# A change to a kernel

A Trainium2 kernel in Tile. Each change is traced through the code before it is run; then its result is given, and at the end why.

## The inputs

From the reference program:

~~~python
kernel_name = 'mk_cond_seq_d1_seqx_r2_a43de0'
~~~

The reference program's inputs, by name, type and shape:

~~~text
x: float32 [16, 512, 512]
cond_1024: float32 [16, 512]
mask_BxSxSx11_ik0: int32 [16, 512, 512, 11]
L0_cond_W_self: float32 [512, 1024]
L0_cond_b_self: float32 [512]
L0_cond_w_bias: float32 [11]
L0_cond_b_bias: float32 []
L0_cond_Wq: float32 [2, 512, 512]
L0_cond_bq: float32 [2, 512]
L0_cond_Wk: float32 [2, 512, 512]
L0_cond_bk: float32 [2, 512]
L0_cond_Wout: float32 [2, 16, 32, 512]
L0_cond_bout: float32 [2, 512]
~~~

## The kernel

This version passes the check below. Parts that the changes do not touch are left out, as marked.

~~~python
from contextlib import ExitStack
import concourse.bass as bass
import concourse.tile as tile
from concourse import mybir
from concourse._compat import with_exitstack
F32 = mybir.dt.float32
I32 = mybir.dt.int32
AF = mybir.ActivationFunctionType
ALU = mybir.AluOpType
AX = mybir.AxisListType
P = 128
NEG = -9000000000000000.0
@with_exitstack
def gat_kernel(
    ctx: ExitStack,
    tc: tile.TileContext,
    xT,
    xn,
    xkvT,
    qT,
    adj,
    wsT,
# ... lines 23 to 33 left out
):
    nc = tc.nc
    B, F, N = xT.shape
    NG, L = adj.shape[3], adj.shape[4]
    H, DH = 16, 32
    C = F // P
    HL = P // DH
    NT = N // P
    BM = B * NG
    S = 2 * NG
    W = H * S
    ND = NG - 1
    WD = H * 2 * ND
    R = P // HL
    HN = (N - NG) // 2
    SCALE = float(1.0 / DH**0.5)
    PSUM = bass.MemoryType.PSUM
    DRAM = bass.MemoryType.DRAM
    const = ctx.enter_context(tc.tile_pool(name="const", bufs=1))
    dram = ctx.enter_context(tc.tile_pool(name="dram", bufs=1, space=DRAM))
    load = ctx.enter_context(tc.tile_pool(name="load", bufs=2))
    sfp = ctx.enter_context(tc.tile_pool(name="sfp", bufs=3))
    msk = ctx.enter_context(tc.tile_pool(name="msk", bufs=2))
    ps_s = ctx.enter_context(tc.tile_pool(name="ps_s", bufs=2, space=PSUM))
    acc = {}
    def bank(name, at=None):
        tag = {} if at is None else {"bufs": 1}
        return acc["pool"].tile([P, 512], F32, tag="acc" if at is None else f"acc{at}", name=name, **tag)
    ctx.enter_context(tc.manual_schedule())
    ws_v = const.tile([P, C, F], F32, name="ws_v")
    ws_s = const.tile([P, 4, 2, F // 2], F32, name="ws_s")
    qw = const.tile([P, C, B], F32, name="qw")
    bo = const.tile([P, C], F32, name="bo")
    wb_sb = const.tile([P, L], F32, name="wb_sb")
    bb_sb = const.tile([P, 1], F32, name="bb_sb")
    kvn = const.tile([P, C, BM], F32, name="kvn")
    g0 = const.tile([P, C, WD], F32, name="g0")
    zero = const.tile([P, HL * 2 * DH], F32, name="zero")
    cq_d = dram.tile([B, H, 2, NG], F32, name="cq_d")
    vw_d = dram.tile([2, C, BM, P], F32, name="vw_d")
    bd_d = dram.tile([C, B, 32, HL, 2, DH], F32, name="bd_d")
    g_d = dram.tile([C * C, P, B - 2, WD // C], F32, name="g_d")
    g1_d = dram.tile([C * C, P, WD // C], F32, name="g1_d")
    nz_d = dram.tile([B, N], F32, name="nz_d")
    xs, xns, rss, adjs, nzs, sfs, cqs, gs, vds = {}, {}, {}, {}, {}, {}, {}, {}, {}
    adds, fulls, wts, outs, held, sf_ps, conds, prods = {}, {}, {}, [], [None] * 3, {}, {}, {}
    sums, parts, us, done = {}, {}, {}, {}
    def behind(one, other):
        if other is not None:
            info = mybir.DependencyInfo(mybir.DependencyClass.Sync, mybir.DependencyReason.DATA)
            tc.add_manual_dep(one.ins, other.ins.name, info, reason="loads in turn")
    def load_x(b, ks=range(C), ins=None):
        if ks[0] == 0:
            xs[b] = load.tile([P, C, N], F32, tag="x", name=f"x{b}", bufs=3)
        at = slice(ks[0], ks[-1] + 1)
        behind(nc.sync.dma_start(xs[b][:, at], xT[b].rearrange("(c p) n -> p c n", p=P)[:, at]), ins)
    def load_xn(b, h, ins=None):
        t = xns[b, h] = load.tile([P, 2, F], F32, tag="xn", name=f"xn{b}_{h}")
        behind(nc.sync.dma_start(t, xn[b].rearrange("(p j) f -> p j f", j=4)[:, 2 * h : 2 * h + 2]), ins)
    def load_adj(b, h, ins=None):
        t = adjs[b, h] = load.tile([P, 2, S * L], I32, tag="adj", name=f"adj{b}_{h}", bufs=3)
        a = adj[b, h * 2 * P : (h + 1) * 2 * P].rearrange("(t p) d m l -> p t (d m l)", p=P)
        behind(nc.sync.dma_start(t, a), ins)
    def load_cq(b):
        cqs[b] = load.tile([P, HL, S], F32, tag="cq", name=f"cq{b}")
        for a in range(HL):
            nc.sync.dma_start(
                cqs[b][bass.ts(a, R)].rearrange("p h m -> p (h m)"),
                cq_d[b : b + 1, bass.ts(a, HL)].rearrange("b h d m -> b (h d m)").partition_broadcast(R),
            )
    def load_keys(b, ks=range(C), ins=None):
        if ks[0] == 0:
            gs[b] = gp.tile([P, C, WD], F32, tag="g", name=f"g{b}")
        src = g1_d if b == 1 else g_d[:, :, b - 2]
        at = slice(C * ks[0], C * (ks[-1] + 1))
        to = gs[b].rearrange("p c (a w) -> p (c a) w", a=C)[:, at]
        behind(nc.sync.dma_start(to, src.rearrange("x p w -> p x w")[:, at]), ins)
    def load_values(b):
        vds[b] = gp.tile([P, HL, 2, DH], F32, tag="vd", name=f"vd{b}", bufs=1)
        for c in range(C):
            nc.sync.dma_start(
                vds[b][bass.ts(c, 32)].rearrange("p e i g -> p (e i g)"), bd_d[c, b].rearrange("r e i g -> r (e i g)")
            )
    def clear_blocks(zero):
        nc.sync.dma_start(
            bd_d.rearrange("c b r e i g -> (c b r) (e i g)").rearrange("(n p) w -> p n w", p=P),
            zero.unsqueeze(1).to_broadcast([P, C * B * 32 // P, HL * 2 * DH]),
        )
    def blocks():
        bb = bd_d.rearrange("c b r e i g -> (c b) r e i g")
        vv = vw_d.rearrange("d c (b m) (e g) -> d (c b) m e g", m=NG, e=HL)
        for e in range(HL):
            for i in range(2):
                j = (e * S) // 32 + i
                for d in range(2):
                    lo = max(e * S + d * NG, 32 * j)
                    hi = min(e * S + (d + 1) * NG, 32 * j + 32)
                    if lo < hi:
                        m, r = lo - e * S - d * NG, lo - 32 * j
                        nc.sync.dma_start(bb[:, r : r + hi - lo, e, i], vv[d, :, m : m + hi - lo, e])
    def row_sum(b, j):
        if j == 0:
            rss[b] = msk.tile([P, 4], F32, tag="rs", name=f"rs{b}")
        t = xns[b, j // 2]
        nc.scalar.activation(t[:, j % 2], t[:, j % 2], AF.Identity, accum_out=rss[b][:, j : j + 1])
    def row_mask(b, queue=nc.sync):
        t = msk.tile([P, 4], F32, tag="nz4", name=f"nz4_{b}")
        nc.gpsimd.tensor_scalar(t, rss[b], 0.0, 0.0, ALU.is_equal, ALU.is_equal)
        queue.dma_start(nz_d[b].rearrange("(p j) -> p j", j=4), t)
    def load_nz(b, ins=None):
        nzs[b] = load.tile([P, N], F32, tag="nz", name=f"nz{b}")
        behind(nc.sync.dma_start(nzs[b], nz_d[b : b + 1].partition_broadcast(P)), ins)
    def row_sums(b):
        t = rss[b] = load.tile([P, 2, F], F32, tag="xn", name=f"rx{b}")[:, 0]
        nc.gpsimd.tensor_add(t, xs[b][:, 0], xs[b][:, 1])
        for k in range(2, C):
            nc.gpsimd.tensor_add(t, t, xs[b][:, k])
    def row_flags(b):
        ps = bank(f"ps_nz{b}")
        nc.tensor.matmul(ps[:, :N], ones, rss[b], start=True, stop=True)
        nzs[b] = load.tile([P, N], F32, tag="nz", name=f"nz{b}")
        nc.vector.tensor_scalar(nzs[b], ps[:, :N], 0.0, None, ALU.not_equal)
    def self_feat(b, f, h, parts=((0, range(C)), (1, range(C)))):
        lo, hi = max(NG, h * N // 2), (h + 1) * N // 2
        for i, ks in parts:
            if (i, ks[0]) == (0, 0):
                if (f, h) == (0, 0):
                    new_self(b)
                held[0] = bank(f"ps_sf{b}_{f}{h}", 3 if (f, h) == (1, 1) else None)
            for k in ks:
                for a in range(HL):
                    nc.tensor.matmul(
                        held[0][bass.ts(a, R), i * N // 2 : i * N // 2 + hi - lo],
                        ws_v[:, k, bass.ds((2 * f + i) * P + a * R, R)], xs[b][:, k, lo:hi],
                        start=(k == 0), stop=(k == C - 1),
                    )
            if (i, ks[-1]) == (1, C - 1):
                sf_ps[b, f, h] = held[0]
    def self_copy(b, f, h):
        lo, hi = max(NG, h * N // 2), (h + 1) * N // 2
        ps = sf_ps.pop((b, f, h))
        for i in range(2):
            nc.vector.scalar_tensor_tensor(
                sfs[b][:, 2 * f + i, lo:hi], nzs[b][:, lo:hi], qw[:, 2 * f + i, b : b + 1],
                ps[:, i * N // 2 : i * N // 2 + hi - lo], ALU.mult, ALU.add,
            )
    def weight_sums():
        (a11, a12), (a21, a22) = [[ws_v[:, 2 * j : 2 * j + 2, bass.ts(i, F // 2)] for j in range(2)] for i in range(2)]
        s1, s2, s3, s4 = (ws_s[:, i] for i in range(4))
        nc.gpsimd.tensor_add(s1, a21, a22)
        nc.gpsimd.tensor_sub(s2, s1, a11)
        nc.gpsimd.tensor_sub(s3, a11, a21)
        nc.gpsimd.tensor_sub(s4, a12, s2)
    def half(l):
        return slice(NG + l * HN, NG + (l + 1) * HN)
    def x_block(b, j, l):
        return xs[b][:, 2 * j : 2 * j + 2, half(l)]
    def x_sum(b, n):
        t = sums[b, n] = xsum.tile([P, 2, HN], F32, tag=f"t{n}", name=f"t{b}_{n}")
        one, two = {
            1: lambda: (x_block(b, 0, 1), x_block(b, 0, 0)),
            2: lambda: (x_block(b, 1, 1), sums[b, 1]),
            3: lambda: (x_block(b, 1, 1), x_block(b, 0, 1)),
            4: lambda: (x_block(b, 1, 0), sums[b, 2]),
        }[n]()
        nc.gpsimd.tensor_sub(t, one, two)
    def product(b, n):
# ... lines 201 to 210 left out
        if n == 1:
            parts[b, "a"] = [bank(f"ps_a{b}_{i}", i) for i in range(2)]
        if n == 2:
            parts[b, "d"] = bank(f"ps_d{b}", 2)
        if n == 5:
            parts[b, "c"] = bank(f"ps_c{b}", 3)
        for i in range(2):
            for k in range(2):
                for a in range(HL):
                    at = i * P + a * R
                    if isinstance(w, tuple):
                        lhs = ws_v[:, 2 * w[1] + k, bass.ds(w[0] * F // 2 + at, R)]
                    else:
                        lhs = ws_s[:, w, k, bass.ds(at, R)]
                    if n in (2, 3, 5):
                        to = parts[b, "d" if n == 2 else "c"][bass.ts(a, R), bass.ts(i, HN)]
                        start = k == 0 if n == 2 else (n, i, k) == (5, 0, 0)
                        stop = k == 1 if n == 2 else (n, i, k) == (3, 1, 1)
                    else:
                        to = parts[b, "a"][i][bass.ts(a, R), :HN]
                        start, stop = (n, k) == (1, 0), (n, k) == (4, 1)
                    nc.tensor.matmul(to, lhs, x[:, k], start=start, stop=stop, skip_group_check=n != 2)
    def partial(b, n, f, l, to=None):
        if to is None:
            to = us[b, n] = xsum.tile([P, 2, HN], F32, tag=f"u{n}", name=f"u{b}_{n}")
        for i in range(2):
            done["partial"] = nc.vector.scalar_tensor_tensor(
                to[:, i], nzs[b][:, half(l)], qw[:, 2 * f + i, b : b + 1], parts[b, "a"][i][:, :HN],
                ALU.mult, ALU.add,
            )
    def block(b, f, l):
        return sfs[b][:, 2 * f : 2 * f + 2, half(l)]
    def joined(b, n, key, f, l):
        nc.vector.tensor_add(
            block(b, f, l), parts[b, key][:, : 2 * HN].rearrange("p (i n) -> p i n", i=2), us.pop((b, n))
        )
    def new_self(b):
        sfs[b] = sfp.tile([P, C, N], F32, tag="sf", name=f"sf{b}")
        nc.scalar.copy(sfs[b][:, :, :NG], kvn[:, :, bass.ts(b, NG)])
    def mask_mul(b, h):
        a = adjs[b, h].rearrange("p t (m l) -> p (t m) l", l=L)
        p = prods[b, h] = (msk if h == 0 or b == 0 else xsum).tile(
            [P, 2 * S, L + 1], F32, tag="prod", name=f"prod{b}_{h}", bufs=1
        )
        if b == 0:
            nc.scalar.copy(p[:, :, :L], a)
            nc.gpsimd.tensor_mul(p[:, :, :L], p[:, :, :L], wb_sb.unsqueeze(1).to_broadcast([P, 2 * S, L]))
        else:
            for l in range(L):
                nc.scalar.activation(p[:, :, l], a[:, :, l], AF.Identity, scale=wb_sb[:, l : l + 1])
    def mask_count(b, h):
        a = adjs[b, h]
        cond = msk.tile([P, 2 * S], F32, tag="cond", name=f"cond{b}_{h}")
        nc.vector.tensor_reduce(cond, a.rearrange("p t (m l) -> p (t m) l", l=L), AX.X, ALU.add)
        nc.gpsimd.tensor_scalar(prods[b, h][:, :, L], cond, 0.0, NEG, ALU.is_le, ALU.mult)
    def mask_sum(b, h):
        add = conds[b, h] = msk.tile([P, 2 * S], F32, tag="add", name=f"add{b}_{h}")
        done["masks"] = nc.vector.tensor_reduce(add, prods.pop((b, h)), AX.X, ALU.add)
        adds[b, h] = msk.tile([P, 2, HL, S], F32, tag="both", name=f"both{b}_{h}")
    def mask_spread(b, h, quarters=range(4)):
        add = conds[b, h]
        for a in quarters:
            for g in range(HL):
                r = bass.ts(g, R)
                nc.scalar.copy(adds[b, h][bass.ts(a, R), :, g], add[r].rearrange("p (t m) -> p t m", t=2))
    def full_add(b, nt):
        f = fulls[b, nt] = msk.tile([P, H * S], F32, tag="full", name=f"full{b}_{nt}").rearrange(
            "p (g h m) -> p g h m", g=HL, m=S
        )
        shape = [P, HL, HL, S]
        nc.gpsimd.tensor_add(
            f, cqs[b].unsqueeze(1).to_broadcast(shape),
            adds[b, nt // 2][:, nt % 2].unsqueeze(2).to_broadcast(shape),
        )
    def scores(b, nt, g, bank, ks=range(C)):
        keys = gs[b].rearrange("p c (a w) -> p c a w", a=HL)
        whole = len(ks) == C
        for j in range(2):
            for k in ks:
                for a in range(HL):
                    nc.tensor.matmul(
                        bank[bass.ts(a, R), bass.ts(j, WD // HL)],
                        sfs[b][:, k, bass.ds(nt * P + (2 * g + j) * R, R)], keys[:, k, a],
                        start=(k == 0 and (whole or j == 0)), stop=(k == C - 1 and (whole or j == 1)),
                    )
    def softmax_view(f):
        return f.rearrange("p (a g) h (d m) -> p a (g h d) m", a=2, m=NG)
    full = [P, 2, H, NG]
    def weigh(b, nt, ps, between=None):
        f = softmax_view(fulls.pop((b, nt)))
        nc.vector.tensor_add(
            f[:, :, :, 1:], ps[:, :, : WD // 2].rearrange("p g (h m) -> p g h m", m=ND), f[:, :, :, 1:]
        )
        mx = ps[:, 0, WD // 2 : WD // 2 + 2 * H].rearrange("p (g h) -> p g h", g=2)
        nc.vector.tensor_reduce(mx, f, AX.X, ALU.max)
        if between is not None:
            between()
        s = soft.tile(full, F32, tag="s", name=f"s{b}_{nt}", bufs=3)
        nc.vector.tensor_sub(s, f, mx.unsqueeze(3).to_broadcast(full))
        return s
    def expo(s):
        sw = s.rearrange("p a h m -> p (a h m)")
        done["exp"] = nc.scalar.activation(sw, sw, AF.Exp)
    def weigh_half(b, nt, bank, s, a):
        f = softmax_view(fulls[b, nt])[:, a]
        nc.vector.tensor_add(
            f[:, :, 1:], bank[:, : WD // 2].rearrange("p (h m) -> p h m", m=ND), f[:, :, 1:]
        )
        mx = bank[:, WD // 2 : WD // 2 + H]
        nc.vector.tensor_reduce(mx, f, AX.X, ALU.max)
        nc.vector.tensor_sub(s[:, a], f, mx.unsqueeze(2).to_broadcast([P, H, NG]))
        nc.scalar.activation(s[:, a], s[:, a], AF.Exp)
    def normal_half(b, nt, s, a, engine):
        sm = soft.tile([P, H], F32, tag="smh", name=f"sm{b}_{nt}{a}")
        nc.vector.tensor_reduce(sm, s[:, a], AX.X, ALU.add)
        nc.vector.reciprocal(sm, sm)
        engine.tensor_mul(s[:, a], s[:, a], sm.unsqueeze(2).to_broadcast([P, H, NG]))
    def turn_half(b, nt, s, a):
        nc.vector.transpose(
            wts[b][:, nt, bass.ts(a, W // 2)], s[:, a].rearrange("p h m -> p (h m)")
        )
    def normal(b, nt, s):
        sm = soft.tile([P, 2, H], F32, tag="sm", name=f"sm{b}_{nt}")
        nc.vector.tensor_reduce(sm, s, AX.X, ALU.add)
        nc.vector.reciprocal(sm, sm)
        done["normal"] = nc.gpsimd.tensor_mul(s, s, sm.unsqueeze(3).to_broadcast(full))
    def turn(b, nt, s):
        if nt == 0:
            wts[b] = work.tile([P, NT, W], F32, tag="wt", name=f"wt{b}")
        nc.vector.transpose(wts[b][:, nt], s.rearrange("p a h m -> p (a h m)"))
    def attend(b, banks, tiles=slice(0, NT), start=True, stop=True):
        wt = wts[b][:, tiles].rearrange("p t (g w) -> p (t g) w", g=HL)
        for i in range(2):
            for e in range(HL):
                j = e * S // 32 + i
                for a in range(HL):
                    r = bass.ts(a, R)
                    nc.tensor.matmul(
                        banks[a][bass.ts(e, DH)].rearrange("p (t n) -> p t n", n=32),
                        vds[b][r, e, i], wt[r, :, bass.ts(j, 32)],
                        start=start and i == 0, stop=stop and i == 1,
                    )
    def finish(b, o, banks):
        for c in range(C):
            add = nc.vector.tensor_add(o[:, c], banks[c], sfs[b][:, c])
            if c == 0:
                done["add"] = add
        for c in range(C):
            relu = nc.scalar.activation(o[:, c], o[:, c], AF.Relu, bias=bo[:, c : c + 1])
            if c == 0:
                done["relu"] = relu
    def residual(b, c, o):
        nc.gpsimd.tensor_add(o[:, c], o[:, c], xs[b][:, c])
        outs.append((b, c, o))
    def store():
        for b, c, o in outs:
            nc.sync.dma_start(out[b, bass.ts(c, P)], o[:, c])
        outs.clear()
    with tc.tile_pool(name="setup", bufs=1) as sp, tc.tile_pool(name="ps_acc", bufs=4, space=PSUM) as acc["pool"]:
        wq_sb = sp.tile([P, 2, C, F], F32, name="wq_sb")
        wo_sb = sp.tile([P, 2, C, F], F32, name="wo_sb")
        khD = sp.tile([P, 2 * C, B * ND], F32, name="khD")
        kvT = sp.tile([P, C, BM], F32, name="kvT")
        q_sb = sp.tile([P, C, B], F32, name="q_sb")
        sel = sp.tile([P, B], F32, name="sel")
        bs_sb = sp.tile([P, C], F32, name="bs_sb")
        bk_sb = sp.tile([P, 2, C], F32, name="bk_sb")
        bq_sb = sp.tile([P, 2, C], F32, name="bq_sb")
        bo_sb = sp.tile([P, 2, C], F32, name="bo_sb")
        bqw = sp.tile([P, 2, C], F32, name="bqw")
        bqbd = sp.tile([P, 2, C, DH], F32, name="bqbd")
        ones = sp.tile([P, P], F32, name="ones")
        br_sb = sp.tile([P, F], F32, name="br_sb")
        ws_q = load.tile([P, C, F], F32, tag="x", name="ws_q", bufs=3)
        wk_sb = [sfp.tile([P, C, F], F32, tag="sf", name=f"wk{d}") for d in range(2)]
        with tc.tile_pool(name="setup_k", bufs=1) as sk:
            xkv = sk.tile([P, C, BM], F32, name="xkv")
            nzk = sk.tile([P, BM], F32, name="nzk")
            rsk = sk.tile([P, BM], F32, name="rsk")
            nc.vector.memset(ones, 1.0)
            ps_q = ps_s.tile([P, 2, 512], F32, tag="s", name="ps_q4")
# ... lines 392 to 395 left out
            for k in range(C):
                nc.gpsimd.affine_select(
                    out=sel, in_=sel, pattern=[[-1, B]], compare_op=ALU.not_equal, fill=1.0,
                    base=-k * DH, channel_multiplier=1,
                )
            warm = bank("ps_warm")
            for _ in range(7):
                nc.tensor.matmul(warm[:, :P], ones, ones, start=True, stop=True)
            def rows(sb, src, queue=nc.sync):
                queue.dma_start(sb, src.rearrange("(c p) f -> p c f", p=P))
            def kv_rows(k, queue=nc.sync):
                rows(xkv[:, k : k + 1], xkvT[bass.ts(k, P)])
                rows(ws_v[:, k : k + 1], wsT[bass.ts(k, P)], queue)
            kv_rows(0, nc.scalar)
            kv_rows(1, nc.scalar)
# ... lines 411 to 435 left out
            def kv_terms(fc, k):
                for a in range(HL):
                    nc.tensor.matmul(
                        kv_ps[fc][bass.ts(a, R), :BM], ws_v[:, k, bass.ds(fc * P + a * R, R)], xkv[:, k],
                        start=(k == 0), stop=(k == C - 1),
                    )
# ... lines 442 to 448 left out
            q4 = sk.tile([P, F], F32, name="q4")
# ... lines 450 to 454 left out
            ps = ps_s.tile([P, 2, 512], F32, tag="s", name="ps_q")
# ... lines 456 to 466 left out
            for fc in range(C):
                qp = sk.tile([P, B, NG], F32, tag="qp", name=f"qp{fc}", bufs=4)
# ... lines 469 to 478 left out
            def key_rows(d, jc):
# ... lines 480 to 487 left out
                kh0 = msk.tile([P, B], F32, tag="kh0", name=f"kh0{d}{jc}", bufs=4)
# ... lines 489 to 494 left out
            def bias_terms(d, c):
                t = msk.tile([P, H * S], F32, tag="full", name=f"bqt{d}{c}")[:, :F]
                nc.vector.scalar_tensor_tensor(
                    t, wq_sb[:, d, c], 1.0, br_sb, ALU.mult, ALU.mult, accum_out=bqw[:, d, c : c + 1],
                )
            def biases():
                nc.vector.tensor_add(bqw, bqw, bq_sb)
                for hl in range(HL):
                    nc.vector.tensor_scalar(
                        bqbd[bass.ts(hl, DH), :, :, hl], bqw[bass.ts(hl, DH)], SCALE, None, ALU.mult
                    )
                nc.vector.tensor_add(bo, bo_sb[:, 0], bo_sb[:, 1])
                nc.vector.tensor_add(bo, bo, bs_sb)
        with tc.tile_pool(name="setup_g", bufs=4) as sg:
            def bias_scores(d):
# ... lines 510 to 515 left out
                if d == 0:
                    stages["c"] = load.tile([P, 2, F], F32, tag="xn", name="c")
# ... lines 518 to 529 left out
            def values(t, ds, k):
# ... lines 531 to 540 left out
                if k == C - 1:
                    v = msk.tile([P, H * S], F32, tag="full", name=f"v{t}{ds[0]}")[:, :F]
# ... lines 543 to 549 left out
            HB = B // 2
            def keys(runs):
                pairs = [ps_s.tile([P, 2, 512], F32, tag="s", name=f"ps_g{runs[0]}{i}") for i in range(2)]
# ... lines 553 to 563 left out
                for fc, hg, d, lo, hi in runs:
                    n = (hi - lo) * HB * ND
                    if (fc, hg) not in stages:
                        stages[fc, hg] = sg.tile([P, B, HL, 2, ND], F32, tag="st", name=f"st{fc}{hg}")
# ... lines 568 to 576 left out
                    if d == 1 and hi == 2:
# ... lines 578 to 580 left out
                        else:
                            nc.gpsimd.tensor_copy(to, of)
                        nc.sync.dma_start(g1_d[C * fc + hg], st[:, 1].rearrange("p h d m -> p (h d m)"))
                        nc.sync.dma_start(g_d[C * fc + hg], st[:, 2:])
            def self_step(b, f, h, i, k):
                self_feat(b, f, h, ((i, (k,)),))
                if (i, k) == (1, C - 1):
                    self_copy(b, f, h)
# ... lines 589 to 598 left out
            }
            plan = "bvv vv vv ccw vv ns ssss sssw vv vv ssss ssss vv vv nww ssss ssss".split()
            halves = [(fc, hg, d, i) for fc in range(C) for hg in range(C) for d in range(2) for i in range(2)]
            bursts = []
            for n in range(0, len(halves), 3):
                runs = []
                for fc, hg, d, i in halves[n : n + 3]:
                    if runs and runs[-1][:3] == (fc, hg, d):
                        runs[-1] = (fc, hg, d, runs[-1][3], i + 1)
                    else:
                        runs.append((fc, hg, d, i, i + 1))
                bursts.append(runs)
            rest = [(d, hg) for hg in range(C) for d in range(2)]
            first = None
            for n, runs in enumerate(bursts):
                for i in range(len(rest)):
                    if i < (4 if n == 0 else 1) or any(fc == 0 and (d, hg) == rest[0] for fc, hg, d, _, _ in runs):
                        key_rows(*rest.pop(0))
                keys(runs)
                if rest:
                    for d in range(2):
                        bias_terms(d, n)
                    continue
                first = n if first is None else first
                for kind in plan[n - first] if n - first < len(plan) else ():
                    f, args = steps[kind].pop(0)
                    f(*args)
# ... lines 626 to 633 left out
                    row_sums(1)
                if n == 13:
                    weight_sums()
                if 10 < n < 15:
                    mask_spread(0, 0, (n - 11,))
                if n == 15:
                    mask_mul(0, 1)
# ... lines 641 to 644 left out
    acc["pool"] = ctx.enter_context(tc.tile_pool(name="ps_loop", bufs=1, space=PSUM))
    soft = ctx.enter_context(tc.tile_pool(name="soft", bufs=2))
    gp = ctx.enter_context(tc.tile_pool(name="gp", bufs=2))
    work = ctx.enter_context(tc.tile_pool(name="work", bufs=2))
    xsum = ctx.enter_context(tc.tile_pool(name="xsum", bufs=1))
    ident = ctx.enter_context(tc.tile_pool(name="one", bufs=1)).tile([P, P], F32, name="ident")
    gs[0] = g0
    with tc.manual_schedule():
        load_keys(1)
        def put_self(banks, lo, hi, q):
            nc.tensor.matmul(
                banks[q][:, : (hi - lo) * P], ident, biased[:, q, lo * P : hi * P], start=True, stop=False
            )
        prev = None
        o = None
        banks = None
        for b in range(B):
            more = b + 1 < B
            if b == 1:
                nc.gpsimd.memset(ident, 0.0)
                nc.gpsimd.affine_select(
                    out=ident, in_=ident, pattern=[[-1, P]], compare_op=ALU.not_equal, fill=1.0,
                    base=0, channel_multiplier=1,
                )
            for nt in range(NT):
                last = not more
                final = last and nt == NT - 1
                store()
                if b == 0 and nt == 1:
                    load_adj(1, 0)
                    load_cq(1)
# ... lines 676 to 678 left out
                    load_xn(2, 1)
                if b == 0 and nt == 2:
                    blocks()
                if nt == 2 and last or nt == 3 and b == 0:
                    load_values(b)
                if final:
                    ps = [bank(f"ps_s{b}_{nt}{g}", g) for g in range(2)]
                else:
                    pair = ps_s.tile([P, 2, 512], F32, tag="s", name=f"ps_s{b}_{nt}")
                    ps = [pair[:, g] for g in range(2)]
                s = None
                if nt == 0:
                    if b == 0:
                        for g in range(2):
                            scores(b, nt, g, ps[g])
                        mask_sum(b, 1)
                    else:
                        mask_mul(b, 1)
                        product(b, 4)
# ... lines 698 to 711 left out
                        mask_sum(b, 1)
                        if more:
                            load_adj(b + 1, 0, done["masks"])
                    mask_spread(b, 1, (0, 1))
                    if last:
                        biased = work.tile([P, C, N], F32, tag="o", name="biased")
                        for c in (2, 3):
                            nc.scalar.activation(biased[:, c], sfs[b][:, c], AF.Identity, bias=bo[:, c : c + 1])
                    s = weigh(b, nt, pair)
                    expo(s)
                    mask_spread(b, 1, (2, 3))
                    if prev is not None:
                        turn(*prev)
                    full_add(b, 1)
                    if more:
                        x_sum(b + 1, 1)
                    else:
                        for c in (2, 3):
                            nc.gpsimd.tensor_add(biased[:, c, N - P :], biased[:, c, N - P :], xs[b][:, c, N - P :])
                if nt == 1:
                    if b > 0:
                        joined(b, 2, "c", 0, 1)
                    if b > 0 and more:
                        load_nz(b + 1, done["exp"])
                        load_cq(b + 1)
                    normal(*prev)
                    if b > 0 and more:
                        load_adj(b + 1, 1, done["normal"])
                    if b == 0:
# ... lines 741 to 745 left out
                    if last:
                        for c in (0, 1):
                            nc.scalar.activation(biased[:, c], sfs[b][:, c], AF.Identity, bias=bo[:, c : c + 1])
                    s = weigh(b, nt, pair)
                    expo(s)
# ... lines 751 to 755 left out
                    if last:
                        for c in (0, 1):
                            nc.gpsimd.tensor_add(biased[:, c], biased[:, c], xs[b][:, c])
                if nt == 2:
                    if more:
                        mask_mul(b + 1, 0)
                    else:
                        full_add(b, NT - 1)
                    if b > 0:
                        banks = [bank(f"ps_o{b - 1}_{q}", q) for q in range(4)]
                        attend(b - 1, banks)
                        o = work.tile([P, C, N], F32, tag="o", name=f"o{b - 1}")
                        finish(b - 1, o, banks)
                        if b + 2 < B:
                            load_xn(b + 2, 0, done["add"])
                            load_xn(b + 2, 1, done["relu"])
                    normal(*prev)
# ... lines 773 to 787 left out
                if nt == 3 and more:
# ... lines 789 to 799 left out
                    if b > 0:
                        load_keys(b + 1, range(2, C), done["masks"])
                    mask_spread(b + 1, 0)
                    for g in range(2):
                        scores(b, nt, g, ps[g])
# ... lines 805 to 815 left out
                if final:
                    normal(*prev)
                    o_last = gp.tile([P, C, WD], F32, tag="g", name=f"o{b}")[:, :, :N]
                    pair = ps_s.tile([P, 2, 512], F32, tag="s", name=f"ps_o{b}_0")
                    most = [pair[:, q] for q in range(2)]
                    most += [bank(f"ps_o{b}_{q}", q) for q in (2, 3)]
                    for g in range(2):
                        scores(b, nt, g, ps[g])
                    for q in range(4):
                        put_self(most, 0, NT - 1, q)
                    s = soft.tile(full, F32, tag="s", name=f"s{b}_{nt}", bufs=3)
                    weigh_half(b, nt, ps[0], s, 0)
# ... lines 828 to 839 left out
        pair = ps_s.tile([P, 2, 512], F32, tag="s", name=f"ps_o{b}_0_2")
        rest = [pair[:, q] for q in range(2)]
        rest += [bank(f"ps_o{b}_{q}_2", q - 2) for q in (2, 3)]
        for lo, hi, banks in ((0, NT - 1, most), (NT - 1, NT, rest)):
            if banks is rest:
                for q in range(4):
                    put_self(rest, lo, hi, q)
            attend(b, [t[:, : (hi - lo) * P] for t in banks], slice(lo, hi), False)
        def end(lo, hi, banks, q):
            ns = slice(lo * P, hi * P)
            nc.vector.tensor_max(o_last[:, q, ns], banks[q][:, : (hi - lo) * P], xs[b][:, q, ns])
        def send(c, lo, hi):
            nc.sync.dma_start(out_b[:, c : c + 2, lo * P : hi * P], o_last[:, c : c + 2, lo * P : hi * P])
        for q in range(2):
            end(0, NT - 1, most, q)
        send(0, 0, NT - 1)
        for q in (2, 3):
            w = (NT - 1) * P
            nc.scalar.activation(o_last[:, q, :w], most[q][:, :w], AF.Relu)
        for n in (2, 3):
            ns = slice(0, (NT - 1) * P)
            nc.gpsimd.tensor_add(o_last[:, n, ns], o_last[:, n, ns], xs[b][:, n, ns])
        send(2, 0, NT - 1)
        for q in range(4):
            end(NT - 1, NT, rest, q)
            if q % 2:
                send(q - 1, NT - 1, NT)
def kernel(**inputs):
    import numpy as np
# ... lines 869 to 872 left out
    mask = given["mask_BxSxSx11_ik0"]
    w = {k[len("L0_cond_"):]: v for k, v in given.items() if k.startswith("L0_cond_")}
    B, N, F = x.shape
    NG = 20
    def chunked(a):
        return np.moveaxis(a.reshape(*a.shape[:-1], F // P, P), -1, 0)
    host = {
        "xT": x.transpose(0, 2, 1),
        "xn": x,
        "xkvT": x[:, :NG].reshape(B * NG, F).T,
        "qT": chunked(given["cond_1024"]).transpose(0, 2, 1),
        "adj": np.stack([mask[:, :, :NG], mask[:, :NG].transpose(0, 2, 1, 3)], axis=2),
        "wsT": w["W_self"].T,
        "b_self": chunked(w["b_self"]),
# ... lines 887 to 895 left out
    }
    nc = bacc.Bacc("TRN2", target_bir_lowering=False, num_devices=1)
    arrays, args = {}, []
    for name, a in host.items():
        a = np.ascontiguousarray(a)
        arrays[f"in_{name}"] = a
        args.append(nc.dram_tensor(f"in_{name}", a.shape, mybir.dt.from_np(a.dtype), kind="ExternalInput").ap())
    args.append(nc.dram_tensor("out_T", (B, F, N), F32, kind="ExternalOutput").ap())
    with tile.TileContext(nc) as tc:
        gat_kernel(tc, *args)
    r = run_bass_kernel_spmd(nc, [arrays], core_ids=[0])
    return np.ascontiguousarray(np.asarray(r.results[0]["out_T"]).transpose(0, 2, 1))
~~~

## The check

Each version is built for the chip and then run in the instruction-level simulator with its race detector on. The run must end, and the outputs must be finite and agree with the reference within bounds. A version can fail by a data race, a semaphore race, a deadlock, NaN or inf, wrong values, a read of memory that it has not written, or a refusal by the build. The simulator fills memory that was never written with NaN and refuses most reads of bytes that still belong to an earlier tile. Tile gives a tile its slot at its first write; tiles of one tag take their slots in the order in which the code first writes them, while other ready work may be reordered; a deadlock over slots is found when the kernel is built.

## Change 1, to the kernel above

~~~diff
--- before.py
+++ after.py
@@ -45,6 +45,10 @@
     ND = NG - 1
     WD = H * 2 * ND
     R = P // HL
+    HA = 2
+    RA = P // HA
+    HH = H // HA
+    WA = WD // HA
     HN = (N - NG) // 2
     SCALE = float(1.0 / DH**0.5)
     PSUM = bass.MemoryType.PSUM
@@ -95,11 +99,11 @@
         a = adj[b, h * 2 * P : (h + 1) * 2 * P].rearrange("(t p) d m l -> p t (d m l)", p=P)
         behind(nc.sync.dma_start(t, a), ins)
     def load_cq(b):
-        cqs[b] = load.tile([P, HL, S], F32, tag="cq", name=f"cq{b}")
-        for a in range(HL):
+        cqs[b] = load.tile([P, HH, S], F32, tag="cq", name=f"cq{b}")
+        for a in range(HA):
             nc.sync.dma_start(
-                cqs[b][bass.ts(a, R)].rearrange("p h m -> p (h m)"),
-                cq_d[b : b + 1, bass.ts(a, HL)].rearrange("b h d m -> b (h d m)").partition_broadcast(R),
+                cqs[b][bass.ts(a, RA)].rearrange("p h m -> p (h m)"),
+                cq_d[b : b + 1, bass.ts(a, HH)].rearrange("b h d m -> b (h d m)").partition_broadcast(RA),
             )
     def load_keys(b, ks=range(C), ins=None):
         if ks[0] == 0:
@@ -109,10 +113,11 @@
         to = gs[b].rearrange("p c (a w) -> p (c a) w", a=C)[:, at]
         behind(nc.sync.dma_start(to, src.rearrange("x p w -> p x w")[:, at]), ins)
     def load_values(b):
-        vds[b] = gp.tile([P, HL, 2, DH], F32, tag="vd", name=f"vd{b}", bufs=1)
-        for c in range(C):
+        vds[b] = gp.tile([P, HA, HL, 2, DH], F32, tag="vd", name=f"vd{b}", bufs=1)
+        for q in range(HL):
             nc.sync.dma_start(
-                vds[b][bass.ts(c, 32)].rearrange("p e i g -> p (e i g)"), bd_d[c, b].rearrange("r e i g -> r (e i g)")
+                vds[b][bass.ts(q, 32)].rearrange("p c e i g -> p c (e i g)"),
+                bd_d[bass.ts(q // HA, HA), b].rearrange("c r e i g -> r c (e i g)"),
             )
     def clear_blocks(zero):
         nc.sync.dma_start(
@@ -161,10 +166,10 @@
                     new_self(b)
                 held[0] = bank(f"ps_sf{b}_{f}{h}", 3 if (f, h) == (1, 1) else None)
             for k in ks:
-                for a in range(HL):
+                for a in range(HA):
                     nc.tensor.matmul(
-                        held[0][bass.ts(a, R), i * N // 2 : i * N // 2 + hi - lo],
-                        ws_v[:, k, bass.ds((2 * f + i) * P + a * R, R)], xs[b][:, k, lo:hi],
+                        held[0][bass.ts(a, RA), i * N // 2 : i * N // 2 + hi - lo],
+                        ws_v[:, k, bass.ds((2 * f + i) * P + a * RA, RA)], xs[b][:, k, lo:hi],
                         start=(k == 0), stop=(k == C - 1),
                     )
             if (i, ks[-1]) == (1, C - 1):
@@ -216,18 +221,18 @@
             parts[b, "c"] = bank(f"ps_c{b}", 3)
         for i in range(2):
             for k in range(2):
-                for a in range(HL):
-                    at = i * P + a * R
+                for a in range(HA):
+                    at = i * P + a * RA
                     if isinstance(w, tuple):
-                        lhs = ws_v[:, 2 * w[1] + k, bass.ds(w[0] * F // 2 + at, R)]
+                        lhs = ws_v[:, 2 * w[1] + k, bass.ds(w[0] * F // 2 + at, RA)]
                     else:
-                        lhs = ws_s[:, w, k, bass.ds(at, R)]
+                        lhs = ws_s[:, w, k, bass.ds(at, RA)]
                     if n in (2, 3, 5):
-                        to = parts[b, "d" if n == 2 else "c"][bass.ts(a, R), bass.ts(i, HN)]
+                        to = parts[b, "d" if n == 2 else "c"][bass.ts(a, RA), bass.ts(i, HN)]
                         start = k == 0 if n == 2 else (n, i, k) == (5, 0, 0)
                         stop = k == 1 if n == 2 else (n, i, k) == (3, 1, 1)
                     else:
-                        to = parts[b, "a"][i][bass.ts(a, R), :HN]
+                        to = parts[b, "a"][i][bass.ts(a, RA), :HN]
                         start, stop = (n, k) == (1, 0), (n, k) == (4, 1)
                     nc.tensor.matmul(to, lhs, x[:, k], start=start, stop=stop, skip_group_check=n != 2)
     def partial(b, n, f, l, to=None):
@@ -266,42 +271,40 @@
     def mask_sum(b, h):
         add = conds[b, h] = msk.tile([P, 2 * S], F32, tag="add", name=f"add{b}_{h}")
         done["masks"] = nc.vector.tensor_reduce(add, prods.pop((b, h)), AX.X, ALU.add)
-        adds[b, h] = msk.tile([P, 2, HL, S], F32, tag="both", name=f"both{b}_{h}")
-    def mask_spread(b, h, quarters=range(4)):
+        adds[b, h] = msk.tile([P, 2, HA, S], F32, tag="both", name=f"both{b}_{h}")
+    def mask_spread(b, h, halves=range(HA)):
         add = conds[b, h]
-        for a in quarters:
-            for g in range(HL):
-                r = bass.ts(g, R)
-                nc.scalar.copy(adds[b, h][bass.ts(a, R), :, g], add[r].rearrange("p (t m) -> p t m", t=2))
+        for a in halves:
+            for g in range(HA):
+                nc.scalar.copy(
+                    adds[b, h][bass.ts(a, RA), :, g], add[bass.ts(g, RA)].rearrange("p (t m) -> p t m", t=2)
+                )
     def full_add(b, nt):
         f = fulls[b, nt] = msk.tile([P, H * S], F32, tag="full", name=f"full{b}_{nt}").rearrange(
-            "p (g h m) -> p g h m", g=HL, m=S
+            "p (g h m) -> p g h m", g=HA, m=S
         )
-        shape = [P, HL, HL, S]
+        shape = [P, HA, HH, S]
         nc.gpsimd.tensor_add(
             f, cqs[b].unsqueeze(1).to_broadcast(shape),
             adds[b, nt // 2][:, nt % 2].unsqueeze(2).to_broadcast(shape),
         )
     def scores(b, nt, g, bank, ks=range(C)):
-        keys = gs[b].rearrange("p c (a w) -> p c a w", a=HL)
-        whole = len(ks) == C
-        for j in range(2):
-            for k in ks:
-                for a in range(HL):
-                    nc.tensor.matmul(
-                        bank[bass.ts(a, R), bass.ts(j, WD // HL)],
-                        sfs[b][:, k, bass.ds(nt * P + (2 * g + j) * R, R)], keys[:, k, a],
-                        start=(k == 0 and (whole or j == 0)), stop=(k == C - 1 and (whole or j == 1)),
-                    )
+        keys = gs[b].rearrange("p c (a w) -> p c a w", a=HA)
+        for k in ks:
+            for a in range(HA):
+                nc.tensor.matmul(
+                    bank[bass.ts(a, RA), :WA], sfs[b][:, k, bass.ds(nt * P + g * RA, RA)], keys[:, k, a],
+                    start=(k == 0), stop=(k == C - 1),
+                )
     def softmax_view(f):
-        return f.rearrange("p (a g) h (d m) -> p a (g h d) m", a=2, m=NG)
+        return f.rearrange("p g h (d m) -> p g (h d) m", m=NG)
     full = [P, 2, H, NG]
     def weigh(b, nt, ps, between=None):
         f = softmax_view(fulls.pop((b, nt)))
         nc.vector.tensor_add(
-            f[:, :, :, 1:], ps[:, :, : WD // 2].rearrange("p g (h m) -> p g h m", m=ND), f[:, :, :, 1:]
+            f[:, :, :, 1:], ps[:, :, :WA].rearrange("p g (h m) -> p g h m", m=ND), f[:, :, :, 1:]
         )
-        mx = ps[:, 0, WD // 2 : WD // 2 + 2 * H].rearrange("p (g h) -> p g h", g=2)
+        mx = ps[:, 0, WA : WA + 2 * H].rearrange("p (g h) -> p g h", g=2)
         nc.vector.tensor_reduce(mx, f, AX.X, ALU.max)
         if between is not None:
             between()
@@ -314,9 +317,9 @@
     def weigh_half(b, nt, bank, s, a):
         f = softmax_view(fulls[b, nt])[:, a]
         nc.vector.tensor_add(
-            f[:, :, 1:], bank[:, : WD // 2].rearrange("p (h m) -> p h m", m=ND), f[:, :, 1:]
+            f[:, :, 1:], bank[:, :WA].rearrange("p (h m) -> p h m", m=ND), f[:, :, 1:]
         )
-        mx = bank[:, WD // 2 : WD // 2 + H]
+        mx = bank[:, WA : WA + H]
         nc.vector.tensor_reduce(mx, f, AX.X, ALU.max)
         nc.vector.tensor_sub(s[:, a], f, mx.unsqueeze(2).to_broadcast([P, H, NG]))
         nc.scalar.activation(s[:, a], s[:, a], AF.Exp)
@@ -339,17 +342,20 @@
             wts[b] = work.tile([P, NT, W], F32, tag="wt", name=f"wt{b}")
         nc.vector.transpose(wts[b][:, nt], s.rearrange("p a h m -> p (a h m)"))
     def attend(b, banks, tiles=slice(0, NT), start=True, stop=True):
-        wt = wts[b][:, tiles].rearrange("p t (g w) -> p (t g) w", g=HL)
-        for i in range(2):
-            for e in range(HL):
-                j = e * S // 32 + i
-                for a in range(HL):
-                    r = bass.ts(a, R)
-                    nc.tensor.matmul(
-                        banks[a][bass.ts(e, DH)].rearrange("p (t n) -> p t n", n=32),
-                        vds[b][r, e, i], wt[r, :, bass.ts(j, 32)],
-                        start=start and i == 0, stop=stop and i == 1,
-                    )
+        wt = wts[b][:, tiles].rearrange("p t (g w) -> p (t g) w", g=HA)
+        for turned in range(HA):
+            for i in range(2):
+                for e in range(HL):
+                    for q in range(HL):
+                        a, half = q // HA, q % HA
+                        c = half ^ turned
+                        r = bass.ts(q, 32)
+                        j = (c * HL + e) * S // 32 + i
+                        nc.tensor.matmul(
+                            banks[HA * a + c][bass.ts(e, DH)].rearrange("p (t h n) -> p t h n", h=HA, n=32)[:, :, half],
+                            vds[b][r, c, e, i], wt[r, :, bass.ts(j, 32)],
+                            start=start and i == 0, stop=stop and i == 1,
+                        )
     def finish(b, o, banks):
         for c in range(C):
             add = nc.vector.tensor_add(o[:, c], banks[c], sfs[b][:, c])
@@ -634,7 +640,7 @@
                     row_sums(1)
                 if n == 13:
                     weight_sums()
-                if 10 < n < 15:
+                if 10 < n < 13:
                     mask_spread(0, 0, (n - 11,))
                 if n == 15:
                     mask_mul(0, 1)
@@ -712,14 +718,14 @@
                         mask_sum(b, 1)
                         if more:
                             load_adj(b + 1, 0, done["masks"])
-                    mask_spread(b, 1, (0, 1))
+                    mask_spread(b, 1, (0,))
                     if last:
                         biased = work.tile([P, C, N], F32, tag="o", name="biased")
                         for c in (2, 3):
                             nc.scalar.activation(biased[:, c], sfs[b][:, c], AF.Identity, bias=bo[:, c : c + 1])
                     s = weigh(b, nt, pair)
                     expo(s)
-                    mask_spread(b, 1, (2, 3))
+                    mask_spread(b, 1, (1,))
                     if prev is not None:
                         turn(*prev)
                     full_add(b, 1)
~~~

### Trace

1. Hunks in order.
- Constants: `HA = 2`, `RA = 64`, `HH = 8`, `WA = WD // 2`.
- `load_cq`: tag `cq` becomes [P, 8, S], two broadcasts of 64 partitions.
- `load_values`: tag `vd` becomes [P, 2, 4, 2, 32], four DMAs of 32 partitions from `bd_d`.
- `self_feat`, `product`: two 64-column matmuls instead of four of 32, same PSUM banks.
- `mask_sum`, `mask_spread`, `full_add`: tag `both` becomes [P, 2, 2, S]; 64-partition copies; broadcast shape [P, 2, 8, S].
- `scores`, `softmax_view`, `weigh`, `weigh_half`: one group of `WA` columns per half-bank; new view.
- `attend`: new loop `turned`, new bank index `HA * a + c`, strided output by `half`.
- Callers of `mask_spread`: `10 < n < 13`, `(0,)`, `(1,)`.

2. Numbers. NG = 20, S = 40, W = 640, ND = 19, WD = 608, WA = 304, HL = 4. `finish` adds a [P, 512] bank to `sfs[b][:, c]` of width N, so N = 512 and NT = 4; F = H·DH = 512, C = 4.

3. `self_feat` and `product`. Do 64-wide outputs cover the same elements? a = 0 writes partitions 0-63 with weight columns 0-63, a = 1 writes 64-127; the flags do not depend on a. The Trainium skill, "PSUM — Partial Sum Buffer", states that a first matmul clears the written-bits of the whole bank on the quadrants it writes. a = 1 touches quadrants 2-3, so it leaves the group of a = 0 intact. In bank "c", (5, 0, 0) clears both halves once and i = 1 then overwrites on clear bits.

4. `scores`. Bank g, partitions 64a..64a+63 hold tokens nt·128 + 64g + r; `keys[:, k, a]` takes columns 304a..304a+303, heads 8a..8a+7. 304 columns fit in 512. One group per bank and quadrant pair, k = 0 starts, k = 3 stops; a call with partial `ks` continues it, since only k == 0 starts. `mx` sits at columns 304..335, the old `WD // 2` place. The callers of `scores` are partly left out.

5. Masks and `cq`. `adds[64a + r, t, g] = add[64g + r, t]`, which matches token 64g + r. `cqs` partitions 64a.. hold heads 8a..8a+7, 320 elements on both sides. `full_add` gives 2·8·40 = 640 = H·S. `softmax_view` yields [P, 2, 16, 20], and 304 = 16·19 fits the view of `ps`. Both halves of `adds` are written: n = 11, 12 give (0,), (1,); the loop calls (0,) and (1,) before `full_add(b, 1)`; `mask_spread(b + 1, 0)` uses the default.

6. Layout into `attend`. The vector transpose works on 32×32 blocks, so quadrant q = 2a + half of `wts` holds tokens 64g + 32·half + n, local columns 32j..32j+31 out of 320. With c = 1, e = 3, i = 1: j = 280 // 32 + 1 = 9, the last of ten blocks. Is the row offset in `bd_d` still right? `blocks` uses j = e·40 // 32 + i, and c·160 = 5·32, so the offset inside a block is unchanged. `load_values` gives quadrant q the chunks 2a, 2a+1, and head 8a + 4c + e belongs to bank 2a + c. The output view "(t h n)" has t = (nt, g), 8·2·32 = 512, token 64t + 32h + n. Indices agree. `vd` grows from 1 KiB to 2 KiB per partition; the SBUF total cannot be formed with lines left out.

7. Written-bits in `attend`. Take bank 0 (a = 0, c = 0), `start=True`. turned = 0: q = 0 (half 0) writes it, i = 0 with start, then i = 1 with stop, for all e. turned = 1: q = 1 (half 1, c = 1 ^ 1 = 0) writes it, i = 0 with start again. Does the second start clear an open group? The half-0 group has both terms by then, and only bits are cleared, so its data stays. Half-1 columns are overwritten at i = 0 and accumulated at i = 1. For the last batch `start` is False: `put_self` starts over all used columns and each `attend` matmul adds. The values come out right.

8. The group flags of the last batch. With `start=False`, turned = 0, i = 1 carries `stop=True` on quadrant e of bank 0, and turned = 1, i = 0 then writes the same quadrant without start. `product` passes `skip_group_check` (for n != 2) and `attend` does not. What that check refuses is not printed and the Trainium skill does not say; it stays a possibility, not a finding.

9. Row tiles against banks. The operands `vds[b][r, c, e, i]` and `wt[r, ...]` start at partition 32q, so q is the row tile. In the old code `banks[a]` was written from `r = bass.ts(a, R)` only: one row tile per bank. Now:
- turned = 0: q = 0, 1, 2, 3 go to banks 0, 1, 2, 3.
- turned = 1: q = 0 goes to bank 1, q = 1 to bank 0, q = 2 to bank 3, q = 3 to bank 2.
Bank 0, quadrant e, is thus written by row tile 0 and then by row tile 1. Within one `turned` the four row tiles use four banks; the sharing arises across the boundary.

10. What orders the two row tiles? The PSUM page warns that different row tiles must not access one bank at the same time, that software has to synchronise them, and that disjoint columns of one bank and quadrant still collide. Tile gives two TensorE instructions queue order only, which does not suffice across row tiles. At the boundary, (turned 0, i 1, e 3, q 1) writes bank 1 quadrant 3; three matmuls later (turned 1, i 0, e 0, q 0) writes bank 1 quadrant 0, and the same quadrant 3 follows twelve matmuls after that. The Trainium skill, "TensorE: Matmul & The Clock Gate", states that matmuls start and end in program order, yet matmuls of distinct row groups run concurrently, a few ns apart. Ending in order does not hold back the start of the later one. `attend` has no `behind` call and no read of the bank between the two passes, so no semaphore separates the writes. The columns by `half` are disjoint, so no byte overlap exists either; the conflict is at bank level. The suspicion stands.

11. Weighing. Shapes, layouts, coverage of `adds` and the written-bits close in steps 3 to 7. The unordered writes from two row tiles into one bank are present in every `attend` call, first at `attend(0, banks)` with b = 1, nt = 2, whatever the schedule. The group check of step 8 is only possible and would concern the last batch. The forecast is a PSUM bank conflict between row tiles in `attend`, reported as a data race.

Verdict before the run: it fails with a data race (chance of passing: 30 in 100).

### Result

The version failed with a data race.

~~~text
PsumBankConflict: PSUM bank conflict (core 0): PE WRITE(ps_o0_1_1481) and the earlier PE WRITE(ps_o0_1_1481) both use PSUM bank 6, partitions 0-31, and nothing orders them: the earlier instruction is PE instruction #704 and engine PE is only synchronized with PE instructions through #670. PSUM collision: two Tensor Engine matmuls from different row tiles (stationary operands at SBUF partitions 32 and 0, tiling mode 32x32) write the same PSUM bank quadrant (partitions 0-31 and 0-31) without ordering. The PE array runs different row tiles of one tiling mode concurrently; on trn2 this is NRT error 1004 (PSUM_COLLISION) at 4 or more fp32 columns per matmul and silently wrong sums at 1-2 columns.
Prior Instruction I-1501 :  PE Matmult out=[dt.float32@ps_o0_1_1481_set+32:[[512, 32], [64, 8], [1, 32]]] in=[dt.float32@wt0_1173_set+82112:[[2560, 32], [320, 8], [1, 32]], dt.float32@vd0_1256_set+16672:[[512, 32], [1, 32]]] start_tensor_calc=False stop_tensor_calc=True tile_size=(32, 32) tile_position=(32, 0) 
Current Instruction I-1516 :  PE Matmult out=[dt.float32@ps_o0_1_1481_set:[[512, 32], [64, 8], [1, 32]]] in=[dt.float32@wt0_1173_set+160:[[2560, 32], [320, 8], [1, 32]], dt.float32@vd0_1256_set+256:[[512, 32], [1, 32]]] start_tensor_calc=True stop_tensor_calc=False tile_size=(32, 32) tile_position=(0, 0) 
~~~

## Trying a fix

Step 10 found this fault. `ps_o0_1` is its bank 1: I-1501 is (turned 0, i 1, e 0, q 1), stationary at partition 32; I-1516 is (turned 1, i 0, e 0, q 0), stationary at 0. A repair must give each bank one row tile.

~~~diff
--- before.py
+++ after.py
@@ -344,21 +344,24 @@
     def attend(b, banks, tiles=slice(0, NT), start=True, stop=True):
         wt = wts[b][:, tiles].rearrange("p t (g w) -> p (t g) w", g=HA)
-        for turned in range(HA):
+        for c in range(HA):
             for i in range(2):
                 for e in range(HL):
                     for q in range(HL):
-                        a, half = q // HA, q % HA
-                        c = half ^ turned
                         r = bass.ts(q, 32)
                         j = (c * HL + e) * S // 32 + i
                         nc.tensor.matmul(
-                            banks[HA * a + c][bass.ts(e, DH)].rearrange("p (t h n) -> p t h n", h=HA, n=32)[:, :, half],
+                            in_bank(banks[q][bass.ts(e, DH)])[:, c],
                             vds[b][r, c, e, i], wt[r, :, bass.ts(j, 32)],
-                            start=start and i == 0, stop=stop and i == 1,
+                            start=start and (c, i) == (0, 0), stop=stop and (c, i) == (HA - 1, 1),
                         )
+    def in_bank(t):
+        return t.rearrange("p (c t n) -> p c t n", c=HA, n=32)
+    def of_bank(t, q, lo=0, hi=NT):
+        v = t[:, bass.ts(q // HA, HA), lo * P : hi * P]
+        return v.rearrange("p c (t h n) -> p c t h n", h=HA, n=32)[:, :, :, q % HA]
     def finish(b, o, banks):
-        for c in range(C):
-            add = nc.vector.tensor_add(o[:, c], banks[c], sfs[b][:, c])
-            if c == 0:
+        for q in range(C):
+            add = nc.vector.tensor_add(of_bank(o, q), in_bank(banks[q]), of_bank(sfs[b], q))
+            if q == 0:
                 done["add"] = add
         for c in range(C):
@@ -659,7 +662,9 @@
         load_keys(1)
         def put_self(banks, lo, hi, q):
-            nc.tensor.matmul(
-                banks[q][:, : (hi - lo) * P], ident, biased[:, q, lo * P : hi * P], start=True, stop=False
-            )
+            for c in range(HA):
+                nc.tensor.matmul(
+                    in_bank(banks[q][:, : (hi - lo) * P])[:, c], ident, of_bank(biased, q, lo, hi)[:, c],
+                    start=c == 0, stop=False,
+                )
         prev = None
         o = None
@@ -853,6 +858,7 @@
             attend(b, [t[:, : (hi - lo) * P] for t in banks], slice(lo, hi), False)
         def end(lo, hi, banks, q):
-            ns = slice(lo * P, hi * P)
-            nc.vector.tensor_max(o_last[:, q, ns], banks[q][:, : (hi - lo) * P], xs[b][:, q, ns])
+            nc.vector.tensor_max(
+                of_bank(o_last, q, lo, hi), in_bank(banks[q][:, : (hi - lo) * P]), of_bank(xs[b], q, lo, hi)
+            )
         def send(c, lo, hi):
             nc.sync.dma_start(out_b[:, c : c + 2, lo * P : hi * P], o_last[:, c : c + 2, lo * P : hi * P])
@@ -862,5 +868,5 @@
         for q in (2, 3):
             w = (NT - 1) * P
-            nc.scalar.activation(o_last[:, q, :w], most[q][:, :w], AF.Relu)
+            nc.scalar.activation(of_bank(o_last, q, 0, NT - 1), in_bank(most[q][:, :w]), AF.Relu)
         for n in (2, 3):
             ns = slice(0, (NT - 1) * P)
~~~

Row tile q now writes only bank q, so the printed conflict cannot arise. Both chunks and half the tokens fill that bank's 2·8·32 = 512 columns, and every printed reader and `put_self` uses the same layout. Each bank and quadrant gets one start and one stop, with the other chunk overwriting on clear bits. Open risks are the three free dimensions in the readers, that single group over two column ranges, and left-out readers of `banks`; a pass is likely. Chance of passing: 82 in 100.

The patched version passed the check.

The pass confirms the new mapping, bank q for row tile q, with its group over two column ranges and the readers' three free dimensions; the patched version was not run on a chip. The patch cures the fault, with no added wait and no loosened check. It gives up the `turned` order and whole chunks per bank: `put_self` issues two matmuls per bank, and each chunk's result is gathered from two banks. The hunks were tested only together. One row tile per bank was a choice and not a must: synchronisation between the two row tiles' writes to a bank would also have met the rule.

## Why change 1 failed

The rule is on the Trainium skill's PSUM page: different row tiles of one tiling mode may not write one bank and quadrant without synchronisation, even at disjoint columns. In the original `attend`, `banks[a]` took `r = bass.ts(a, R)`, so each bank had one row tile and queue order was enough.

A chip is exposed too (not run): page and message give error 1004 from 4 fp32 columns per matmul when such writes overlap, and these write 8·32 = 256.

The trace in hindsight. Steps 9 and 10 decided it: the table of q against bank, then no semaphore at the `turned` boundary. Step 10 counted the quadrant 3 pair of bank 1 (3 + 12 = 15 apart); the message names the earlier quadrant 0 pair, also 15 apart. The call is the one step 11 named.

Step 8's doubt about the failing version stays open: its run stopped before the last batch. The patched version does not test that pattern, since its stop comes only with the last c and i, and it passed without `skip_group_check` in `attend`. Steps 3, 4 and 6 rested partly on left-out lines (`product`, `keys`, `values`); the patched version changes none of the lines of steps 3 to 5 or `load_values`, and its pass supports them.

To carry over. When a change re-maps matmuls whose operands take only some of the array's rows (32 or 64 partitions) to PSUM banks, list for each bank and quadrant the start partitions of the operands that write it over the whole loop. Two different row tiles of one tiling mode on one bank and quadrant with nothing that orders their writes conflict, even at disjoint columns.
